# A change to a kernel

A Trainium2 kernel in raw Bass. Each change is traced through the code before it is run; then its result is given, and at the end why.

## The inputs

From the reference program:

~~~python
kernel_name = 'mk_prb_d1_jaxref_r4_42e5b3'
~~~

The reference program's inputs, by name, type and shape:

~~~text
L0_attn_x: float32 [8, 512, 256]
L0_attn_in_proj_w: float32 [512, 256]
L0_attn_in_proj_b: float32 [512]
L0_attn_conv_w: float32 [256, 1, 4]
L0_attn_conv_b: float32 [256]
L0_attn_bc_w: float32 [32, 256]
L0_attn_bc_b: float32 [32]
L0_attn_dt_w: float32 [256, 256]
L0_attn_dt_b: float32 [256]
L0_attn_A_log: float32 [256, 16]
L0_attn_D: float32 [256]
L0_attn_out_w: float32 [256, 256]
L0_attn_out_b: float32 [256]
L0_attn_ln_g: float32 [256]
L0_attn_ln_b: float32 [256]
L0_ffn_rw1: float32 [256, 256]
L0_ffn_rb1: float32 [256]
L0_ffn_rw2: float32 [256, 8]
L0_ffn_rb2: float32 [8]
L0_ffn_we1: float32 [8, 256, 1024]
L0_ffn_be1: float32 [8, 1024]
L0_ffn_we2: float32 [8, 1024, 256]
L0_ffn_be2: float32 [8, 256]
~~~

## The kernel

This version passes the check below. Parts that the changes do not touch are left out, as marked.

~~~python
from contextlib import ExitStack
import concourse.bass as bass
from concourse import mybir
from concourse.alu_op_type import AluOpType as ALU
ACT = mybir.ActivationFunctionType
AX = mybir.AxisListType
F32 = mybir.dt.float32
BF16 = mybir.dt.bfloat16
I32 = mybir.dt.int32
P = 128
B, L, D = 8, 512, 256
KD = D // P
NST, TAPS = 16, 4
E, H, TOPK = 8, 1024, 2
KH = H // P
TOK = B * L
TT = TOK // P
TB = L // P
EPS = 1e-5
MT = TOPK * TOK // P + E - 1
STEPS = 9
assert STEPS * B - 1 == MT
MC = MT + 3
PARTS = 96
BW = H + D
WBUF = 3
assert STEPS % WBUF == 0
C_INB, C_CW, C_CB, C_DTB, C_D, C_AL, C_RB1, C_BCB, NCOL = 0, 4, 12, 14, 16, 18, 50, 52, 53
W_IN, W_BC, W_DT, W_OUT, NW = 0, 512, 608, 864, 1120
K_ID, K_IOTA, K_J, K_128, K_RST, K_TOK, K_PAD, NK = 0, 128, 256, 256 + MC, 288 + MC, 544 + MC, 576 + MC, 577 + MC
def held(eng, value):
    return value if isinstance(value, int) else eng.to_reg(value)
def build(nc, x, cols, rows, wmix, wroute, brows, we1, we2, consts, constb, out):
    ctx = ExitStack()
    with ctx:
        def sb(name, shape, dt=F32):
            return ctx.enter_context(nc.sbuf_tensor(name, shape, dt))
        def sem(name):
            return ctx.enter_context(nc.semaphore(name))
        psum = {n: ctx.enter_context(nc.psum_tensor("ps_" + n, [P, 512], F32))
                for n in ("up0", "up1", "tr0", "tr1", "yx", "bb", "bc", "fr")}
        xn_d = nc.dram_tensor("xn_scratch", [TOK, D], F32, kind="Internal").ap()
        xnt_d = nc.dram_tensor("xnt_scratch", [B * P, KD * L], F32, kind="Internal").ap()
        w1s = sb("w1s", [P, WBUF, KD, H])
        w2 = sb("w2", [P, E, KH, D])
        wm = sb("wm", [P, KD, NW])
        col = sb("col", [P, NCOL])
        dhalf = sb("dhalf", [P, KD])
        aneg = col[:, C_AL:C_AL + KD * NST].rearrange("p (k n) -> p k n", k=KD)
        gam = sb("gam", [P, D])
        ident = sb("ident", [P, P])
        sel = sb("sel", [PARTS, 32], BF16)
        bpart = sb("bpart", [PARTS, BW], BF16)
        bcpart = sb("bcpart", [PARTS, L], BF16)
        bcnext = sb("bcnext", [PARTS, L], BF16)
        te_i = sb("te_i", [P, MC], I32)
        gid = sb("gid", [P, MC], I32)
        sid = sb("sid", [P, MC], I32)
        wslot = sb("wslot", [P, MC])
        gcur = sb("gcur", [P, 1], I32)
        scur = sb("scur", [P, 1], I32)
        stat = sb("stat", [P, TB, 6])
        mv = sb("mv", [P, TB, 2])
        rstd = sb("rstd", [P, TB])
        ring = sb("ring", [P, 2, KD, L])
        da = sb("da", [P, 2, KD, L])
        xx = sb("xx", [P, 2, KD, L])
        xnt, xc = xx[:, 0, :, :], xx[:, 1, :, :]
        gd = sb("gd", [P, 2, KD, L])
        gs, dtt = gd[:, 0, :, :], gd[:, 1, :, :]
        u = sb("u", [P, KD, L])
        xs = sb("xs", [P, KD, L + TAPS - 1])
        sp = sb("sp", [P, KD, L])
        y = sb("y", [P, KD, L])
        xtok = sb("xtok", [P, TB, D])
        xg = sb("xg", [P, D])
        xgt = sb("xgt", [P, KD, P])
        th = sb("th", [P, H])
        ht = sb("ht", [P, WBUF, KH, P])
        bup = bpart[:, 0:H].rearrange("p (e c) -> p e c", c=P)
        yo = sb("yo", [P, D])
        rt_i = sb("rt_i", [P, TB], I32)
        scrap = sb("scrap", [P, 1])
        rt_t = sb("rt_t", [P, TB])
        RSQ = 12
        def rsqrt_part(dve, n, res, var, ti, tf, done, c):
            if n > 0:
                dve.wait_ge(done, c + n)
            if n == 0:
                dve.tensor_scalar(var, var, EPS, None, ALU.add).then_inc(done, 1)
            elif n == 1:
                dve.tensor_single_scalar(ti, var.bitcast(I32), 1, ALU.logical_shift_right).then_inc(done, 1)
            elif n == 2:
                dve.tensor_scalar(res.bitcast(I32), ti, -1.0, float(0x5F3759DF), ALU.mult, ALU.add).then_inc(done, 1)
            elif n % 3 == 0:
                dve.tensor_tensor(tf, res, res, ALU.mult).then_inc(done, 1)
# ... lines 97 to 100 left out
        def rsqrt(dve, res, var, ti, tf, done, c):
            for n in range(RSQ):
                rsqrt_part(dve, n, res, var, ti, tf, done, c)
            dve.wait_ge(done, c + RSQ)
# ... lines 105 to 107 left out
        def flat(a):
            return a.rearrange("p k l -> p (k l)")
# ... lines 110 to 133 left out
        XP = 4
# ... lines 135 to 158 left out
        with nc.Block() as block:
# ... lines 160 to 166 left out
                def store(h, q):
                    sync.wait_ge(s_xn, h * 8 + 4 * q + 4)
                    sync.dma_start(xn_v[h * 2 + q], xnb[q]).then_inc(s_xn_stored[q], 16)
                    sync.wait_ge(s_xt_copied, h * 4 + 2 * q + 2)
                    sync.dma_start(xnt_v[h * 2 + q], xtb[q]).then_inc(s_xt_stored[q], 16)
# ... lines 172 to 190 left out
                def statistics(n):
                    if n % 2 == 0:
                        dve.wait_ge(s_x[n // 2], 16)
                    for t in range(n * TB, n * TB + TB):
                        dve.bn_stats(stat1[:, t, :], xall[:, t, :]).then_inc(s_stats, 1)
                    dve.wait_ge(s_stats, n * TB + TB)
                    for t in range(n * TB, n * TB + TB):
                        dve.bn_aggr(mv1[:, t, :], stat1[:, t, :]).then_inc(s_meanvar, 1)
                def invert(piece):
                    at = slice(piece * 2 * TB, (piece + 1) * 2 * TB)
                    dve.wait_ge(s_meanvar, (piece + 1) * 2 * TB)
                    rsqrt(dve, rstd1[:, at], mv1[:, at, 1], ti1[:, at], tf1[:, at], s_rsqrt, piece * RSQ)
                def norm(h, q):
                    if h > 0:
                        dve.wait_ge(s_xn_stored[q], h * 16)
                        dve.wait_ge(s_turned, (h * 2 + q) * 2 - 2)
                        dve.wait_ge(s_residual, h * 2 + q - 1)
                    for j in range(TB):
                        t = (h * 2 + q) * TB + j
                        dve.tensor_scalar(xnb[q][:, j, :], xall[:, t, :], mv1[:, t, 0:1], rstd1[:, t:t + 1],
                                          ALU.subtract, ALU.mult).then_inc(s_xn, 1)
                def hidden(h, q):
                    for m in range(KD):
                        dve.wait_ge(s_route_tanh, h * 4 + 2 * q + m + 1)
                        dve.scalar_tensor_tensor(rv[q][:, m, :], rt[:, m, :], 1.0, rv[q][:, m, :],
                                                 ALU.add, ALU.mult).then_inc(s_route_hidden, 1)
# ... lines 217 to 242 left out
            def _(pe):
                def turn(h, q):
                    pe.wait_ge(s_xn, h * 8 + 4 * q + 4)
                    pe.wait_ge(s_xt_copied, h * 4 + 2 * q)
                    for k in range(KD):
                        ps = psum[f"up{k}"]
                        for j in range(TB):
                            mm = pe.transpose(ps[:, j * P:(j + 1) * P], xnb[q][:, j, k * P:(k + 1) * P], ident[:, :])
                        mm.then_inc(s_turned, 1)
                def route(h, q):
                    pe.wait_ge(s_xt_copied, h * 4 + 2 * q + 2)
                    pe.wait_ge(s_route_v, h * 4 + 2 * q)
                    for m in range(KD):
                        for k in range(KD):
                            mm = pe.matmul(psum[f"tr{m}"][:, :], wr[:, k, m * P:(m + 1) * P], xtb[q][:, k, :],
                                           start=(k == 0), stop=(k == KD - 1))
                        mm.then_inc(s_route_mm, 1)
                def logits(h, q):
                    pe.wait_ge(s_route_hidden, h * 4 + 2 * q + 2)
                    pe.wait_ge(s_logits, h * 2 + q + 1)
                    for j in range(TB):
                        for k in range(KD):
                            mm = pe.matmul(psum["yx"][:, j * E:(j + 1) * E], rv[q][:, k, j * P:(j + 1) * P],
                                           wr[:, k, 256:264], start=(k == 0), stop=(k == KD - 1))
                    mm.then_inc(s_logits_mm, 1)
# ... lines 268 to 283 left out
            def _(act):
# ... lines 285 to 293 left out
                def copy_xt(h, q):
                    act.wait_ge(s_xt_stored[q], h * 16)
                    for k in range(KD):
                        act.wait_ge(s_turned, h * 4 + 2 * q + k + 1)
                        act.activation(xtb[q][:, k, :], psum[f"up{k}"][:, :], ACT.Copy).then_inc(s_xt_copied, 1)
                def hidden(h, q):
                    act.wait_ge(s_route_hidden, h * 4 + 2 * q)
                    for m in range(KD):
                        act.wait_ge(s_route_mm, h * 4 + 2 * q + m + 1)
                        act.activation(rv[q][:, m, :], psum[f"tr{m}"][:, :], ACT.Identity,
                                       bias=col[:, C_RB1 + m:C_RB1 + m + 1]).then_inc(s_route_v, 1)
                        act.wait_ge(s_route_v, h * 4 + 2 * q + m + 1)
                        act.activation(rt[:, m, :], rv[q][:, m, :], ACT.Tanh, scale=0.5).then_inc(s_route_tanh, 1)
                def copy_logits(h, q):
                    act.wait_ge(s_logits_mm, h * 2 + q + 1)
                    act.activation(logit[:, bass.ts(h * 2 + q, TB), :],
                                   psum["yx"][:, 0:TB * E].rearrange("p (j e) -> p j e", e=E),
                                   ACT.Copy).then_inc(s_logits, 1)
                act.wait_ge(s_const, 48)
# ... lines 313 to 333 left out
        both = th[:, P:2 * P].bitcast(BF16)
        KT = TOPK * TT
# ... lines 336 to 341 left out
        CH = 8
        NCH = KT // CH
        ob = [ring[:, q, :, :].rearrange("p k (a c) -> p (k a) c", c=P) for q in range(2)]
        pair = [a.rearrange("p b k l -> p (b k l)") for a in (da[:, :, :, :], gd[:, :, :, :])]
        oa = [a[:, 2 * CH * MC:3 * CH * MC].rearrange("p (a c) -> p a c", c=MC) for a in pair]
# ... lines 347 to 358 left out
        s_tables = sem("s_tables")
        s_sum = sem("s_sum")
        s_scanned = sem("s_scanned")
        s_a = sem("s_a")
        s_pad = sem("s_pad")
# ... lines 364 to 379 left out
        s_dtx = sem("s_dtx")
        s_y_start = sem("s_y_start")
        s_y_gated = sem("s_y_gated")
        s_out1_ready = sem("s_out1_ready")
        s_out1_read = sem("s_out1_read")
        s_b_spread = sem("s_b_spread")
        s_c_spread = sem("s_c_spread")
        s_times_b = sem("s_times_b")
        s_decay = sem("s_decay")
        s_times_c = sem("s_times_c")
        s_ln_stats = sem("s_ln_stats")
        s_ln_meanvar = sem("s_ln_meanvar")
        s_ln_rsqrt = sem("s_ln_rsqrt")
        s_ln_normed = sem("s_ln_normed")
        s_ln_scaled = sem("s_ln_scaled")
        s_gather_ids = sem("s_gather_ids")
        s_scatter_ids = sem("s_scatter_ids")
        s_gathered = sem("s_gathered")
        s_x_turned = sem("s_x_turned")
        s_x_copied = sem("s_x_copied")
        s_up_ready = sem("s_up_ready")
        s_tanh = sem("s_tanh")
        s_hidden = sem("s_hidden")
        s_down_ready = sem("s_down_ready")
        s_weighed = sem("s_weighed")
        s_scattered = sem("s_scattered")
        CT = KD * (TAPS - 1)
        IN = 8
        NU = NST // IN
        xsv = xs[:, :, TAPS - 1:]
        bcf = sp[0:PARTS, 1, :]
        yx_y, tr_x = psum["yx"][:, 0:D], psum["tr1"][:, 0:D]
        F_G0, F_G1, F_IN0, F_IN1, F_BC, F_DT0, F_DT1, F_OUT = range(5, 13)
        FS = 8
        F_OUT_LAST = F_OUT - 5
        def positive(n):
            return not isinstance(n, int) or n > 0
        with nc.Block() as block:
            @block.sync
            def _(sync):
                def load_xnt(b):
                    sync.wait_ge(s_fr_ready, b * FS - FS + F_G1 + 1)
                    sync.dma_start(xnt, xnt_v[b]).then_inc(s_xnt, 16)
                def load_xtok(b):
                    sync.wait_ge(s_out_rows, (b + B) * 16)
                    sync.dma_start(xtok[:, :, :], xn_v[b]).then_inc(s_xtok, 16)
                for q in range(2):
                    sync.wait_ge(s_xt_stored[q], 16 * B // 2)
                sync.dma_start(xnt, xnt_v[0]).then_inc(s_xnt, 16)
                for e in range(E):
                    if e == E - 1:
                        sync.wait_ge(s_bias_parts, 2)
                    if e == 0:
                        sync.wait_ge(s_out_rows, 16 * B)
                    sync.dma_start(w2[:, e, :, :], we2[e].rearrange("(k p) d -> p k d", p=P)).then_inc(s_w, 16)
                def load_w1(b, i):
                    j, q = b * STEPS + i, i % WBUF
                    e = sync.value_load(te_i[0:1, bass.ds(j, 1)], min_val=0, max_val=E - 1)
                    if positive(b) or i >= WBUF:
                        sync.wait_ge(s_up_ready, j * 2 - 2 * WBUF + 2)
                    sync.dma_start(w1s[:, q, :, :],
                                   we1[bass.ds(e, 1)].rearrange("o (k p) h -> p (o k) h", p=P)).then_inc(s_w1[q], 16)
                def batch(b, first=False, last=False):
                    for i in range(WBUF if first else 0, STEPS - 1 if last else STEPS):
                        load_w1(b, i)
                        if i == 4 and not last:
                            load_xnt(b + 1)
                        if i == 7 and not first:
                            load_xtok(b)
                sync.wait_ge(s_tables, 2)
# ... lines 450 to 457 left out
            def _(pool):
                def gather(j):
                    if positive(j):
                        pool.wait_ge(s_gathered, j * 16)
                    pool.tensor_copy(gcur[:, :], gid[:, bass.ds(j, 1)]).then_inc(s_gather_ids, 1)
                    this, last = held(pool, j + 1), held(pool, j)
                    pool.wait_ge(s_tables, 2)
                    pool.wait_ge(s_gather_ids, this)
                    if positive(j):
                        pool.wait_ge(s_x_turned, last)
                    pool.indirect_dma_start(xg[:, :], None, xn_d[:, :],
                                            bass.IndirectOffsetOnAxis(ap=gcur[:, :], axis=0)).then_inc(s_gathered, 16)
                def scatter(s, b, i):
                    if positive(s):
                        pool.wait_ge(s_scattered, s * 16)
                    if i == 4:
                        pool.wait_ge(s_out_rows, (b + B) * 16)
                    pool.tensor_copy(scur[:, :], sid[:, bass.ds(s, 1)]).then_inc(s_scatter_ids, 1)
                    this = held(pool, s + 1)
                    pool.wait_ge(s_tables, 2)
                    pool.wait_ge(s_scatter_ids, this)
                    pool.wait_ge(s_weighed, this)
                    pool.indirect_dma_start(out[:, :], bass.IndirectOffsetOnAxis(ap=scur[:, :], axis=0), yo[:, :], None,
                                            bounds_check=TOK - 1, oob_is_err=False,
                                            compute_op=ALU.add).then_inc(s_scattered, 16)
                def add_state(b, i, r):
                    g = b * NST + i * NU + r
                    if i == 0 and r == 0:
                        pool.wait_ge(s_y_start, (b + 1) * KD)
                    if positive(g):
                        pool.wait_ge(s_sum, g)
                    pool.wait_ge(s_times_c, g + 1)
                    pool.tensor_tensor(y[:, :, :], y[:, :, :], ring[:, r, :, :], ALU.add).then_inc(s_sum, 1)
                def finish(b):
                    pool.wait_ge(s_ln_normed, (b + 1) * TB)
                    pool.tensor_tensor(xtok[:, :, :], xtok[:, :, :],
                                       gam[:, :].unsqueeze(1).to_broadcast([P, TB, D]), ALU.mult).then_inc(s_ln_scaled, 1)
                def add_out(b, tiles, scaled):
                    pool.wait_ge(s_scattered, tiles * 16)
                    pool.wait_ge(s_ln_scaled, scaled)
                    pool.dma_start(out_v[b], xtok[:, :, :], accum_op=ALU.add).then_inc(s_out_rows, 16)
                def step(b, i, prev=None, last=False):
                    s = b * STEPS + i
                    if i < IN:
                        add_state(b, i, 0)
                    if not (last and i >= STEPS - 4):
                        gather(s + 3)
                    if not (last and i == STEPS - 1):
                        scatter(s, b, i)
                    if i < IN and not (last and i == IN - 1):
                        add_state(b, i, 1)
                    if i == 3 and prev is not None:
                        finish(prev)
                        add_out(prev, s + 1, prev + 1)
                pool.wait_ge(s_bias_in, 48)
                pool.wait_ge(s_const_rows, 48)
                n = [0]
                def link(ins):
                    n[0] += 1
                    ins.then_inc(s_bias_step, 1)
                    pool.wait_ge(s_bias_step, n[0])
                for r in range(3):
                    rows_e = stage1[32 * r:32 * r + E, :]
                    link(pool.tensor_tensor(rows_e, rows_e, rowb[32 * r:32 * r + E, 0:D], ALU.add))
# ... lines 522 to 532 left out
                def weights_in(i, q, first=False):
                    placed, rows_in = held(pool, i * 2 + q - 1), held(pool, i * 2 + q + 1)
                    pool.wait_ge(s_values, 1)
                    if not first:
                        pool.wait_ge(s_placed, placed)
                    pool.wait_ge(s_tile_onehot, rows_in)
# ... lines 539 to 568 left out
            def _(act):
                act.activation(aneg, aneg, ACT.Exp).then_inc(s_a, 1)
                def conv_in(b, m, f):
                    act.wait_ge(s_fr_ready, f + 1)
                    if positive(b):
                        act.wait_ge(s_dt, b)
                    act.activation(xsv[:, m, :], psum["fr"][:, :], ACT.Identity,
                                   bias=col[:, C_INB + m:C_INB + m + 1]).then_inc(s_fr_read, 1)
                    if positive(b):
                        act.wait_ge(s_dtx, b)
                    else:
# ... lines 580 to 584 left out
                def gate_in(b, m, f):
                    if positive(b) and m == 0:
                        act.wait_ge(s_y_gated, b)
                    act.wait_ge(s_fr_ready, f + 1)
                    act.activation(gs[:, m, :], psum["fr"][:, :], ACT.Identity,
                                   bias=col[:, C_INB + KD + m:C_INB + KD + m + 1]).then_inc(s_fr_read, 1)
                    act.wait_ge(s_dt, b + 1)
                    act.wait_ge(s_fr_read, f + 1)
                    act.activation(sp[:, m, :], gs[:, m, :], ACT.Tanh, scale=0.5).then_inc(s_gate_tanh, 1)
                def conv_tanh(b):
                    for m in range(KD):
                        act.wait_ge(s_taps, (b + 1) * CT)
                        act.activation(xsv[:, m, :], xc[:, m, :], ACT.Tanh, scale=0.5).then_inc(s_conv_tanh, 1)
                def bc_in(b, f):
                    if positive(b):
                        act.wait_ge(s_gate, b * KD)
                    else:
                        act.wait_ge(s_link, 1)
                        act.wait_ge(s_bias_step, 3)
                    act.wait_ge(s_fr_ready, f + 1)
                    if positive(b):
                        act.wait_ge(s_bc_taken, b)
                    act.activation(bcf, psum["fr"][0:PARTS, :], ACT.Identity,
                                   bias=col[0:PARTS, C_BCB:C_BCB + 1]).then_inc(s_bc_full, 1)
                    act.activation(bcnext[:, :], psum["fr"][0:PARTS, :], ACT.Identity,
                                   bias=col[0:PARTS, C_BCB:C_BCB + 1]).then_inc(s_fr_read, 1)
                def dt_in(b, m, f):
                    act.wait_ge(s_fr_ready, f + 1)
                    if m == 1:
                        act.wait_ge(s_bc_parts, b * 4 + 4)
                    act.activation(sp[:, m, :], psum["fr"][:, :], ACT.Abs,
                                   bias=col[:, C_DTB + m:C_DTB + m + 1]).then_inc(s_softplus, 1)
                    act.activation(xsv[:, m, :], psum["fr"][:, :], ACT.Identity,
                                   bias=col[:, C_DTB + m:C_DTB + m + 1]).then_inc(s_fr_read, 1)
                def exp_dt(b):
                    act.wait_ge(s_softplus, b * 4 + 2)
                    act.activation(sp[:, :, :], sp[:, :, :], ACT.Exp, scale=-1.0).then_inc(s_softplus, 1)
                def ln_dt(b):
                    act.wait_ge(s_softplus, b * 4 + 3)
                    act.activation(sp[:, :, :], sp[:, :, :], ACT.Ln, bias=1.0).then_inc(s_softplus, 1)
                    act.activation(scrap[:, :], col[:, 0:1], ACT.Exp)
                def start_sum(b):
                    if positive(b):
                        act.wait_ge(s_out1_read, b)
                    else:
                        act.wait_ge(s_tables, 2)
                    for m in range(KD):
                        act.activation(y[:, m, :], xc[:, m, :], ACT.Copy, scale=dhalf[:, m:m + 1]).then_inc(s_y_start, 1)
                def decay(b, i, r):
                    g = b * NST + i * NU + r
                    if i == 0 and r == 0:
                        act.wait_ge(s_dt, b + 1)
                    act.wait_ge(s_scanned, g + 1)
                    for k in range(KD):
                        n = i * NU + r
                        act.activation(da[:, r, k, 1:], dtt[:, k, 1:], ACT.Exp,
                                       scale=aneg[:, k, n:n + 1]).then_inc(s_decay, 1)
                def copy_x(j):
                    act.wait_ge(s_x_turned, j + 1)
                    if positive(j):
                        act.wait_ge(s_up_ready, j * 2)
                    act.activation(xgt[:, :, :], tr_x.rearrange("p (k c) -> p k c", k=KD), ACT.Copy).then_inc(s_x_copied, 1)
                def tanh_h(j, q, h, reused=True):
                    act.wait_ge(s_up_ready, j * 2 + h + 1)
                    if h == 0 and reused:
                        act.wait_ge(s_down_ready, j - WBUF + 1)
                    act.activation(ht[:, q, 4 * h:4 * h + 4, :],
                                   psum[f"up{h}"][:, :].rearrange("p (k c) -> p k c", c=P), ACT.Tanh,
                                   scale=0.5).then_inc(s_tanh, 1)
                def weigh(j):
                    act.wait_ge(s_down_ready, j + 1)
                    if positive(j):
                        act.wait_ge(s_scattered, j * 16)
                    act.activation(yo[:, :], yx_y, ACT.Copy, scale=wslot[:, bass.ds(j, 1)]).then_inc(s_weighed, 1)
                def normalise(b):
                    act.wait_ge(s_ln_shift, b + 1)
                    for j in range(TB):
                        act.activation(xtok[:, j, :], xtok[:, j, :], ACT.Identity, scale=rstd[:, j:j + 1],
                                       bias=rt_t[:, j:j + 1]).then_inc(s_ln_normed, 1)
                def step(b, i, prev=None, last=False):
                    s, f = b * STEPS + i, b * FS
                    prepare = not last
                    if i < IN:
                        decay(b, i, 0)
                    if i == 8 and prepare:
                        ln_dt(b + 1)
                    if not (last and i >= STEPS - 2):
                        for h in range(2):
                            tanh_h(s + 1, (i + 1) % WBUF, h, positive(b) or i + 1 >= WBUF)
                    if i in (0, 1):
                        gate_in(b, i, f + F_G0 + i)
                    if i in (2, 3) and prepare:
                        conv_in(b + 1, i - 2, f + F_IN0 + i - 2)
                    if i == 4 and prepare:
                        conv_tanh(b + 1)
                    if i == 5 and prepare:
                        bc_in(b + 1, f + F_BC)
                    if i in (6, 7) and prepare:
                        dt_in(b + 1, i - 6, f + F_DT0 + i - 6)
                    if i < IN:
                        decay(b, i, 1)
                    if not (last and i >= STEPS - 3):
                        copy_x(s + 2)
                    if not (last and i == STEPS - 1):
                        weigh(s)
                    if i == 2 and prev is not None:
                        normalise(prev)
                    if i == 7 and prepare:
                        exp_dt(b + 1)
                    if i == 8 and prepare:
                        start_sum(b + 1)
# ... lines 696 to 726 left out
            def _(dve):
# ... lines 728 to 731 left out
                def tap(b, m, t):
                    if t == 1:
                        dve.wait_ge(s_tap0, b * KD + m + 1)
                    else:
                        dve.wait_ge(s_taps, b * CT + (TAPS - 1) * m + t - 1)
                    w = C_CW + TAPS * m + t
                    dve.scalar_tensor_tensor(xc[:, m, :], xs[:, m, t:t + L], col[:, w:w + 1], xc[:, m, :],
                                             ALU.mult, ALU.add).then_inc(s_taps, 1)
                def gate(b, m):
                    dve.wait_ge(s_gate_tanh, b * KD + m + 1)
                    dve.scalar_tensor_tensor(gs[:, m, :], sp[:, m, :], 1.0, gs[:, m, :], ALU.add,
                                             ALU.mult).then_inc(s_gate, 1)
                def conv_act(b, m):
                    dve.wait_ge(s_conv_tanh, b * KD + m + 1)
                    dve.scalar_tensor_tensor(xc[:, m, :], xsv[:, m, :], 1.0, xc[:, m, :], ALU.add,
                                             ALU.mult).then_inc(s_conv, 1)
                def bc_parts(b, f):
                    dve.wait_ge(s_bc_full, b + 1)
                    dve.wait_ge(s_fr_read, f + 1)
                    dve.tensor_tensor(bcf, bcf, bcnext[:, :], ALU.subtract).then_inc(s_bc_parts, 1)
                    dve.wait_ge(s_bc_parts, b * 4 + 1)
                    for r in (1, 2):
                        dve.tensor_copy(bcnext[32 * r:32 * r + 32, :], bcf[32 * r:32 * r + 32, :]).then_inc(s_bc_parts, 1)
                    dve.wait_ge(s_bc_parts, b * 4 + 3)
                    dve.tensor_tensor(bcnext[64:96, :], bcf[64:96, :], bcnext[64:96, :], ALU.subtract).then_inc(s_bc_parts, 1)
                def take_bc(b):
                    if positive(b):
                        dve.wait_ge(s_c_spread, b * NST)
                    dve.wait_ge(s_bc_parts, b * 4 + 4)
                    dve.tensor_copy(bcpart[:, :], bcnext[:, :]).then_inc(s_bc_taken, 1)
                def inputs(b):
                    if positive(b):
                        dve.wait_ge(s_decay, b * NST * KD)
                    dve.wait_ge(s_softplus, b * 4 + 4)
                    dve.scalar_tensor_tensor(dtt[:, :, :], xsv, 0.0, sp[:, :, :], ALU.max, ALU.add).then_inc(s_dt, 1)
                    dve.wait_ge(s_dt, b + 1)
                    dve.scalar_tensor_tensor(u[:, :, :], xc, 0.5, dtt[:, :, :], ALU.mult, ALU.mult).then_inc(s_dtx, 1)
                def hidden(j, q, h):
                    dve.wait_ge(s_tanh, j * 2 + h + 1)
                    half = ht[:, q, 4 * h:4 * h + 4, :]
                    dve.scalar_tensor_tensor(half, half, 1.0, psum[f"up{h}"][:, :].rearrange("p (k c) -> p k c", c=P),
                                             ALU.add, ALU.mult).then_inc(s_hidden, 1)
                def times_b(b, i, r):
                    g = b * NST + i * NU + r
                    if i == 0 and r == 0:
                        dve.wait_ge(s_dtx, b + 1)
                    dve.wait_ge(s_b_spread, g + 1)
                    if positive(g - 1):
                        dve.wait_ge(s_sum, g - 1)
                    dve.tensor_tensor(ring[:, r, :, :], u[:, :, :],
                                      psum["bb"][:, :].unsqueeze(1).to_broadcast([P, KD, L]),
                                      ALU.mult).then_inc(s_times_b, 1)
                def scan(b, i, r):
                    g = b * NST + i * NU + r
                    row = ring[:, r, :, :]
                    dve.wait_ge(s_times_b, g + 1)
                    dve.wait_ge(s_decay, g * 2 + 2)
                    dve.tensor_tensor_scan(row.rearrange("p k l -> p (k l)"),
                                           da[:, r, :, :].rearrange("p k l -> p (k l)"),
                                           row.rearrange("p k l -> p (k l)"), 0.0, ALU.mult,
                                           ALU.add).then_inc(s_scanned, 1)
                def times_c(b, i, r):
                    g = b * NST + i * NU + r
                    row = ring[:, r, :, :]
                    dve.wait_ge(s_scanned, g + 3)
                    dve.wait_ge(s_c_spread, g + 1)
                    dve.tensor_tensor(row, row, psum["bc"][:, :].unsqueeze(1).to_broadcast([P, KD, L]),
                                      ALU.mult).then_inc(s_times_c, 1)
                def gated(b):
                    dve.wait_ge(s_sum, (b + 1) * NST)
                    dve.wait_ge(s_gate, (b + 1) * KD)
                    dve.scalar_tensor_tensor(y[:, :, :], y[:, :, :], 0.5, gs[:, :, :], ALU.mult,
                                             ALU.mult).then_inc(s_y_gated, 1)
                def add_xn(b, f):
                    dve.wait_ge(s_xtok, b * 16 + 16)
                    dve.wait_ge(s_fr_ready, f + 1)
                    dve.tensor_tensor(xtok[:, 0:2, :], xtok[:, 0:2, :],
                                      psum["fr"][:, :].rearrange("p (j d) -> p j d", j=2), ALU.add).then_inc(s_fr_read, 1)
                    dve.wait_ge(s_out1_ready, b + 1)
                    dve.tensor_tensor(xtok[:, 2:4, :], xtok[:, 2:4, :],
                                      psum["bc"][:, :].rearrange("p (j d) -> p j d", j=2), ALU.add).then_inc(s_out1_read, 1)
                def statistics(b, j, f):
                    if j == 0:
                        dve.wait_ge(s_fr_read, f + 1)
                        dve.wait_ge(s_out1_read, b + 1)
                    dve.bn_stats(stat[:, j, :], xtok[:, j, :]).then_inc(s_ln_stats, 1)
                def mean_var(b):
                    counted = held(dve, b * TB + TB)
                    dve.wait_ge(s_a, 2)
                    dve.wait_ge(s_ln_stats, counted)
                    for j in range(TB):
                        dve.bn_aggr(mv[:, j, :], stat[:, j, :]).then_inc(s_ln_meanvar, 1)
                def invert(b, n):
                    if n == 0:
                        dve.wait_ge(s_ln_meanvar, b * TB + TB)
                    rsqrt_part(dve, n, rstd[:, :], mv[:, :, 1], rt_i[:, :], rt_t[:, :], s_ln_rsqrt, b * RSQ)
                def shift(b):
                    dve.wait_ge(s_ln_rsqrt, (b + 1) * RSQ)
                    dve.scalar_tensor_tensor(rt_t[:, :], mv[:, :, 0], -1.0, rstd[:, :], ALU.mult,
                                             ALU.mult).then_inc(s_ln_shift, 1)
                def between(b, i, k, prev, prepare):
                    f = b * FS
                    if i == 0 and prev is not None and k in (0, 1, 5, 6):
                        statistics(prev, (0, 1, 5, 6).index(k), prev * FS + F_OUT)
                    if i == 0 and prev is not None and k == 7:
                        mean_var(prev)
                    if i == 1 and prev is not None:
                        invert(prev, k)
                    if i in (2, 3) and prepare and k >= 5:
# ... lines 841 to 843 left out
                def step(b, i, prev=None, last=False):
                    s, f = b * STEPS + i, b * FS
                    prepare = not last
                    more = not (last and i >= STEPS - 2)
                    q = (i + 1) % WBUF
                    if i < IN:
                        times_b(b, i, 0)
                        between(b, i, 0, prev, prepare)
                        scan(b, i, 0)
                        between(b, i, 1, prev, prepare)
                        times_c(b, i, 0)
                        between(b, i, 2, prev, prepare)
                        if more:
                            hidden(s + 1, q, 0)
                        between(b, i, 3, prev, prepare)
                        if more:
                            hidden(s + 1, q, 1)
                        between(b, i, 4, prev, prepare)
                        times_b(b, i, 1)
                        between(b, i, 5, prev, prepare)
                        scan(b, i, 1)
                        between(b, i, 6, prev, prepare)
                        times_c(b, i, 1)
                        between(b, i, 7, prev, prepare)
                    if i in (0, 1):
                        gate(b, i)
                    if i == 1 and prev is not None:
                        for n in range(8, RSQ):
                            invert(prev, n)
                        shift(prev)
                    if i == 5 and prepare:
                        bc_parts(b + 1, f + F_BC)
                    if i == 8 and prepare:
                        take_bc(b + 1)
                        inputs(b + 1)
                        gated(b)
                        hidden(s + 1, q, 0)
                        hidden(s + 1, q, 1)
                        add_xn(b, f + F_OUT)
                steps = [0]
                def link(ins):
                    steps[0] += 1
                    ins.then_inc(s_link, 1)
                    dve.wait_ge(s_link, steps[0])
# ... lines 888 to 920 left out
                dve.wait_ge(s_counts, 2)
                tot = psum["bc"][:, 0:256]
                link(dve.tensor_tensor_scan(incl.rearrange("p e t -> p (e t)"), k_rst, tot, 0.0, ALU.mult, ALU.add))
                link(dve.tensor_tensor(slot, incl, tot.rearrange("p (e t) -> p e t", e=E), ALU.subtract))
# ... lines 925 to 931 left out
                link(dve.tensor_scalar(st128, st, float(P), None, ALU.mult))
                link(dve.tensor_tensor(slot, slot, psum["bb"][:, 0:256].rearrange("p (e t) -> p e t", e=E), ALU.add))
                link(dve.tensor_tensor(slot, slot, st128.unsqueeze(2).to_broadcast([P, E, TT]), ALU.add))
                for k, top in enumerate((top0, top1)):
# ... lines 936 to 949 left out
                def one_hot(i, q, first=False):
                    if not first:
                        dve.wait_ge(s_weights_in, i * 2 + q - 1)
                        dve.wait_ge(s_ids_in[q], i)
                    dve.tensor_tensor(oa[q], k_j.unsqueeze(1).to_broadcast([P, CH, MC]),
                                      af[:, bass.ts(i * 2 + q, CH)].unsqueeze(2).to_broadcast([P, CH, MC]),
                                      ALU.is_equal).then_inc(s_tile_onehot, 1)
                    if not first:
                        dve.wait_ge(s_placed, i * 2 + q - 1)
                    dve.tensor_tensor(ob[q], k_iota.unsqueeze(1).to_broadcast([P, CH, P]),
# ... lines 960 to 972 left out
                bc_parts(0, 2)
                take_bc(0)
                with dve.Fori(1, NCH // 2) as i:
                    one_hot(i, 0)
                    one_hot(i, 1)
                big = nslot_big.rearrange("p (c e) -> p c e", e=E)
                link(dve.tensor_tensor(big, st.unsqueeze(1).to_broadcast([P, MC, E]),
                                       k_j.unsqueeze(2).to_broadcast([P, MC, E]), ALU.is_le))
                link(dve.tensor_reduce(wslot[:, :], big, AX.X, ALU.add))
                link(dve.tensor_scalar(te_i[:, :], wslot[:, :], -1.0, None, ALU.add))
                dve.wait_ge(s_placed, NCH)
                ids = psum["up0"][:, 0:MC]
                link(dve.tensor_scalar(sid[:, :], ids, k_pad, None, ALU.add))
                dve.tensor_scalar(wslot[:, :], psum["up0"][:, MC:2 * MC], 0.5, None, ALU.mult).then_inc(s_tables, 1)
                dve.tensor_scalar(gid[:, :], ids, k_pad, float(TOK - 1), ALU.add, ALU.min).then_inc(s_tables, 1)
                for r in range(2):
                    dve.memset(da[:, r, :, 0], 0.0).then_inc(s_scanned, 1)
                inputs(0)
                for h in range(2):
                    hidden(0, 0, h)
                for i in range(2):
                    step(0, i)
                with dve.Fori(0, B - 1) as b:
                    for i in range(2, STEPS):
                        step(b, i)
                    for i in range(2):
                        step(b + 1, i, prev=b)
                for i in range(2, STEPS - 1):
                    step(B - 1, i, last=True)
                dve.wait_ge(s_times_c, B * NST)
                dve.wait_ge(s_sum, B * NST - 1)
                dve.tensor_tensor(y[:, :, :], y[:, :, :], ring[:, 1, :, :], ALU.add).then_inc(s_sum, 1)
                gated(B - 1)
                add_xn(B - 1, (B - 1) * FS + F_OUT_LAST)
                for j in range(TB):
                    statistics(B - 1, j, (B - 1) * FS + F_OUT_LAST)
                mean_var(B - 1)
                for n in range(RSQ):
                    invert(B - 1, n)
                dve.wait_ge(s_ln_rsqrt, B * RSQ)
                for j in range(TB):
                    dve.tensor_scalar(xtok[:, j, :], xtok[:, j, :], mv[:, j, 0:1], rstd[:, j:j + 1],
                                      ALU.subtract, ALU.mult).then_inc(s_ln_normed, 1)
                for j in range(TB):
                    dve.wait_ge(s_ln_normed, (B - 1) * TB + j + 1)
                    dve.tensor_tensor(xtok[:, j, :], xtok[:, j, :], gam[:, :], ALU.mult).then_inc(s_ln_scaled, 1)
            @block.tensor
            def _(pe):
                def project(at, rows_out, f, src):
                    if positive(f):
                        pe.wait_ge(s_fr_read, f)
                    for k in range(KD):
                        mm = pe.matmul(psum["fr"][0:rows_out, :], wm[:, k, at:at + rows_out], src[:, k, :],
                                       start=(k == 0), stop=(k == KD - 1))
                    mm.then_inc(s_fr_ready, 1)
                def proj_in(b, m, f):
                    if m == 0:
                        pe.wait_ge(s_xnt, b * 16 + 16)
                    project(W_IN + m * P, P, f, xnt)
                def proj_bc(b, f):
                    pe.wait_ge(s_conv, b * KD + KD)
                    project(W_BC, PARTS, f, xc)
                def proj_dt(m, f):
                    project(W_DT + m * P, P, f, xc)
                def proj_out(b, f):
                    pe.wait_ge(s_y_gated, b + 1)
                    pe.wait_ge(s_fr_read, f)
                    for o, (bank, ready) in enumerate((("fr", s_fr_ready), ("bc", s_out1_ready))):
                        for c in range(2):
                            j = 2 * o + c
                            dst = psum[bank][:, c * D:(c + 1) * D]
                            pe.matmul(dst, sel[:, E:E + 1].to_broadcast([PARTS, P]), bpart[:, H:BW],
                                      start=True, stop=False)
                            for k in range(KD):
                                mm = pe.matmul(dst, y[:, k, j * P:(j + 1) * P], wm[:, k, W_OUT:W_OUT + D],
                                               start=False, stop=(k == KD - 1))
                        mm.then_inc(ready, 1)
                def spread_b(b, i, r):
                    g, n = b * NST + i * NU + r, i * NU + r
                    if i == 0 and r == 0:
                        pe.wait_ge(s_bc_taken, b + 1)
                    if positive(g):
                        pe.wait_ge(s_times_b, g)
                    pe.matmul(psum["bb"][:, :], sel[:, n:n + 1].to_broadcast([PARTS, P]), bcpart[:, :],
                              start=True, stop=True).then_inc(s_b_spread, 1)
                def spread_c(b, i, r):
                    g, n = b * NST + i * NU + r, i * NU + r + NST
                    if positive(g):
                        pe.wait_ge(s_times_c, g)
                        if i == 0 and r == 0:
                            pe.wait_ge(s_out1_read, b)
                    pe.matmul(psum["bc"][:, :], sel[:, n:n + 1].to_broadcast([PARTS, P]), bcpart[:, :],
                              start=True, stop=True).then_inc(s_c_spread, 1)
                def turn_x(j):
                    pe.wait_ge(s_gathered, j * 16 + 16)
                    if positive(j):
                        pe.wait_ge(s_x_copied, j)
                    for k in range(KD):
                        mm = pe.transpose(tr_x[:, k * P:(k + 1) * P], xg[:, k * P:(k + 1) * P], ident[:, :])
                    mm.then_inc(s_x_turned, 1)
                def expert(j):
                    return pe.value_load(te_i[0:1, bass.ds(j, 1)], min_val=0, max_val=E - 1)
                def up(b, i, e, h):
                    j, q = b * STEPS + i, i % WBUF
                    if h == 0:
                        pe.wait_ge(s_x_copied, j + 1)
                        pe.wait_ge(s_w1[q], b * (16 * STEPS // WBUF) + 16 * (i // WBUF) + 16)
                    if positive(j):
                        pe.wait_ge(s_hidden, j * 2 - 1 + h)
                    bank = psum[f"up{h}"]
                    pe.matmul(bank[:, :], bup[:, bass.ds(e, 1), :],
                              sel[:, 4 * h:4 * h + 4].unsqueeze(2).to_broadcast([PARTS, 4, P]),
                              start=True, stop=False)
                    for c in range(4):
                        at = (4 * h + c) * P
                        for k in range(KD):
                            mm = pe.matmul(bank[:, c * P:(c + 1) * P], w1s[:, q, k, at:at + P], xgt[:, k, :],
                                           start=False, stop=(c == 3 and k == KD - 1))
                    mm.then_inc(s_up_ready, 1)
                def down(j, q, e, half):
                    if half == 0:
                        if positive(j):
                            pe.wait_ge(s_weighed, j)
                        else:
                            pe.wait_ge(s_w, 16 * E)
                        pe.matmul(yx_y, sel[:, bass.ds(e, 1)].to_broadcast([PARTS, P]), bpart[:, H:BW],
                                  start=True, stop=False)
                    pe.wait_ge(s_hidden, j * 2 + half + 1)
                    for k in range(half * KH // 2, (half + 1) * KH // 2):
                        mm = pe.matmul(yx_y, ht[:, q, k, :], w2[:, bass.ds(e, 1), k, :], start=False, stop=(k == KH - 1))
                    if half == 1:
                        mm.then_inc(s_down_ready, 1)
                def step(b, i, e, e_next, last=False):
                    s, f = b * STEPS + i, b * FS
                    prepare = not last
                    first_layer = not (last and i >= STEPS - 2)
                    second_layer = not (last and i == STEPS - 1)
                    if i < IN:
                        spread_b(b, i, 0)
                    if first_layer:
                        up(b, i + 1, e_next, 0)
                    if i < IN:
                        spread_c(b, i, 0)
                    if i in (0, 1):
                        proj_in(b, KD + i, f + F_G0 + i)
                    if i in (2, 3) and prepare:
                        proj_in(b + 1, i - 2, f + F_IN0 + i - 2)
                    if i in (6, 7) and prepare:
                        proj_dt(i - 6, f + F_DT0 + i - 6)
                    if first_layer:
                        up(b, i + 1, e_next, 1)
                    e_after = None if last and i >= STEPS - 3 else expert(s + 2)
                    if i == 5 and prepare:
                        proj_bc(b + 1, f + F_BC)
                    if second_layer:
                        down(s, i % WBUF, e, 0)
                    if i < IN:
                        spread_b(b, i, 1)
                    if second_layer:
                        if not (last and i >= STEPS - 3):
                            turn_x(s + 2)
                        down(s, i % WBUF, e, 1)
                    if i < IN:
                        spread_c(b, i, 1)
                    if i == 8:
                        proj_out(b, f + (F_OUT_LAST if last else F_OUT))
                    return e_next, e_after
                proj_in(0, 0, 0)
                proj_in(0, 1, 1)
                pe.wait_ge(s_both, 1)
                pe.matmul(psum["bb"][:, 0:256], tri, both, start=True, stop=True).then_inc(s_counts, 1)
                pe.matmul(psum["bc"][:, 0:256], ones, both, start=True, stop=True).then_inc(s_counts, 1)
                def place(i, q, a, first, last):
                    return pe.matmul(psum["up0"][:, 0:2 * MC], ob[q][:, a, :],
                                     ov[q][:, a, :, :].rearrange("p v c -> p (v c)"), start=first, stop=last)
                def chunk(i, q, first, last):
                    pe.wait_ge(s_pos_onehot, i * 2 + q + 1)
                    pe.wait_ge(s_ids_in[q], i + 1)
                    pe.wait_ge(s_weights_in, i * 2 + q + 1)
                    for a in range(CH):
                        mm = place(i, q, a, first and a == 0, last and a == CH - 1)
                    mm.then_inc(s_placed, 1)
                proj_bc(0, 2)
                chunk(0, 0, True, False)
                proj_dt(0, 3)
                chunk(0, 1, False, False)
                proj_dt(1, 4)
                with pe.Fori(1, NCH // 2 - 1) as i:
                    chunk(i, 0, False, False)
                    chunk(i, 1, False, False)
                chunk(NCH // 2 - 1, 0, False, False)
                chunk(NCH // 2 - 1, 1, False, True)
                turn_x(0)
                pe.wait_ge(s_tables, 2)
                e = expert(0)
                pe.wait_ge(s_bias_parts, 2)
                for h in range(2):
                    up(0, 0, e, h)
                turn_x(1)
                e_next = expert(1)
                for i in range(2):
# ... lines 1174 to 1184 left out
_ORDER = ("x", "cols", "rows", "wmix", "wroute", "brows", "we1", "we2", "consts", "constb")
def kernel(**inputs):
# ... lines 1187 to 1191 left out
    def by_part(v):
        return v.reshape(-1, P).T
    def rows_of(w):
        return w.reshape(KD, P, -1).transpose(1, 0, 2)
# ... lines 1196 to 1201 left out
    lay = {
        "x": a["attn_x"].reshape(TOK, D),
        "cols": np.concatenate([by_part(a["attn_in_proj_b"]), a["attn_conv_w"].reshape(KD, P, TAPS).transpose(1, 0, 2).reshape(P, -1),
                                by_part(a["attn_conv_b"]), by_part(a["attn_dt_b"]), by_part(a["attn_D"]),
                                a["attn_A_log"].reshape(KD, P, NST).transpose(1, 0, 2).reshape(P, -1),
                                by_part(a["ffn_rb1"]), by_part(bcb)], axis=1),
        "rows": np.concatenate([a["attn_ln_g"], a["attn_ln_b"], a["ffn_rb2"]]),
# ... lines 1209 to 1218 left out
        np.eye(P, dtype=np.float32), one * p, one * np.arange(MC, dtype=np.float32),
# ... lines 1220 to 1225 left out
    for name in _ORDER:
        v = np.ascontiguousarray(lay[name])
        arrays[f"in_{name}"] = v
        args.append(nc.dram_tensor(f"in_{name}", v.shape, mybir.dt.from_np(v.dtype), kind="ExternalInput").ap())
    res = nc.dram_tensor("out_0", (TOK, D), F32, kind="ExternalOutput").ap()
# ... lines 1231 to 1234 left out
~~~

## The check

Each version is built for the chip and then run in the instruction-level simulator with its race detector on. The run must end, and the outputs must be finite and agree with the reference within bounds. A version can fail by a data race, a semaphore race, a deadlock, NaN or inf, wrong values, a read of memory that it has not written, or a refusal by the build. The simulator fills memory that was never written with NaN and refuses most reads of bytes that still belong to an earlier tile.

## Change 1, to the kernel above

~~~diff
--- before.py
+++ after.py
@@ -24,6 +24,8 @@
 PARTS = 96
 BW = H + D
 WBUF = 3
+RING = 4
+assert NST % RING == 0
 assert STEPS % WBUF == 0
 C_INB, C_CW, C_CB, C_DTB, C_D, C_AL, C_RB1, C_BCB, NCOL = 0, 4, 12, 14, 16, 18, 50, 52, 53
 W_IN, W_BC, W_DT, W_OUT, NW = 0, 512, 608, 864, 1120
@@ -38,7 +40,9 @@
         def sem(name):
             return ctx.enter_context(nc.semaphore(name))
         psum = {n: ctx.enter_context(nc.psum_tensor("ps_" + n, [P, 512], F32))
-                for n in ("up0", "up1", "tr0", "tr1", "yx", "bb", "bc", "fr")}
+                for n in ("up0", "up1", "yx", "bb", "bc", "fr")}
+        drive = ctx.enter_context(nc.psum_tensor("ps_drive", [P, KD, L], F32))
+        psum["tr0"], psum["tr1"] = drive[:, 0, :], drive[:, 1, :]
         xn_d = nc.dram_tensor("xn_scratch", [TOK, D], F32, kind="Internal").ap()
         xnt_d = nc.dram_tensor("xnt_scratch", [B * P, KD * L], F32, kind="Internal").ap()
         w1s = sb("w1s", [P, WBUF, KD, H])
@@ -62,7 +66,7 @@
         stat = sb("stat", [P, TB, 6])
         mv = sb("mv", [P, TB, 2])
         rstd = sb("rstd", [P, TB])
-        ring = sb("ring", [P, 2, KD, L])
+        ring = sb("ring", [P, RING, KD, L])
         da = sb("da", [P, 2, KD, L])
         xx = sb("xx", [P, 2, KD, L])
         xnt, xc = xx[:, 0, :, :], xx[:, 1, :, :]
@@ -408,7 +412,7 @@
         NU = NST // IN
         xsv = xs[:, :, TAPS - 1:]
         bcf = sp[0:PARTS, 1, :]
-        yx_y, tr_x = psum["yx"][:, 0:D], psum["tr1"][:, 0:D]
+        yx_y, tr_x = psum["yx"][:, 0:D], psum["yx"][:, D:2 * D]
         F_G0, F_G1, F_IN0, F_IN1, F_BC, F_DT0, F_DT1, F_OUT = range(5, 13)
         FS = 8
         F_OUT_LAST = F_OUT - 5
@@ -487,7 +491,8 @@
                     if positive(g):
                         pool.wait_ge(s_sum, g)
                     pool.wait_ge(s_times_c, g + 1)
-                    pool.tensor_tensor(y[:, :, :], y[:, :, :], ring[:, r, :, :], ALU.add).then_inc(s_sum, 1)
+                    pool.tensor_tensor(y[:, :, :], y[:, :, :], ring[:, (i * NU + r) % RING, :, :],
+                                       ALU.add).then_inc(s_sum, 1)
                 def finish(b):
                     pool.wait_ge(s_ln_normed, (b + 1) * TB)
                     pool.tensor_tensor(xtok[:, :, :], xtok[:, :, :],
@@ -776,23 +781,24 @@
                     if i == 0 and r == 0:
                         dve.wait_ge(s_dtx, b + 1)
                     dve.wait_ge(s_b_spread, g + 1)
-                    if positive(g - 1):
-                        dve.wait_ge(s_sum, g - 1)
-                    dve.tensor_tensor(ring[:, r, :, :], u[:, :, :],
+                    dve.wait_ge(s_scanned, g + 2)
+                    dve.tensor_tensor(drive[:, :, :], u[:, :, :],
                                       psum["bb"][:, :].unsqueeze(1).to_broadcast([P, KD, L]),
                                       ALU.mult).then_inc(s_times_b, 1)
                 def scan(b, i, r):
                     g = b * NST + i * NU + r
-                    row = ring[:, r, :, :]
+                    row = ring[:, (i * NU + r) % RING, :, :]
                     dve.wait_ge(s_times_b, g + 1)
                     dve.wait_ge(s_decay, g * 2 + 2)
+                    if positive(b) or i * NU + r >= RING:
+                        dve.wait_ge(s_sum, g - RING + 1)
                     dve.tensor_tensor_scan(row.rearrange("p k l -> p (k l)"),
                                            da[:, r, :, :].rearrange("p k l -> p (k l)"),
-                                           row.rearrange("p k l -> p (k l)"), 0.0, ALU.mult,
+                                           drive[:, :, :].rearrange("p k l -> p (k l)"), 0.0, ALU.mult,
                                            ALU.add).then_inc(s_scanned, 1)
                 def times_c(b, i, r):
                     g = b * NST + i * NU + r
-                    row = ring[:, r, :, :]
+                    row = ring[:, (i * NU + r) % RING, :, :]
                     dve.wait_ge(s_scanned, g + 3)
                     dve.wait_ge(s_c_spread, g + 1)
                     dve.tensor_tensor(row, row, psum["bc"][:, :].unsqueeze(1).to_broadcast([P, KD, L]),
@@ -1001,7 +1007,7 @@
                     step(B - 1, i, last=True)
                 dve.wait_ge(s_times_c, B * NST)
                 dve.wait_ge(s_sum, B * NST - 1)
-                dve.tensor_tensor(y[:, :, :], y[:, :, :], ring[:, 1, :, :], ALU.add).then_inc(s_sum, 1)
+                dve.tensor_tensor(y[:, :, :], y[:, :, :], ring[:, RING - 1, :, :], ALU.add).then_inc(s_sum, 1)
                 gated(B - 1)
                 add_xn(B - 1, (B - 1) * FS + F_OUT_LAST)
                 for j in range(TB):
@@ -1124,13 +1130,13 @@
                     e_after = None if last and i >= STEPS - 3 else expert(s + 2)
                     if i == 5 and prepare:
                         proj_bc(b + 1, f + F_BC)
+                    if not (last and i >= STEPS - 3):
+                        turn_x(s + 2)
                     if second_layer:
                         down(s, i % WBUF, e, 0)
                     if i < IN:
                         spread_b(b, i, 1)
                     if second_layer:
-                        if not (last and i >= STEPS - 3):
-                            turn_x(s + 2)
                         down(s, i % WBUF, e, 1)
                     if i < IN:
                         spread_c(b, i, 1)
~~~

### Trace

1. The hunks in order.
- `RING = 4`, with `NST % RING == 0`.
- PSUM: `tr0`, `tr1` leave the dictionary; new `drive` of shape [P, 2, 512] fp32; `tr0`, `tr1` become its two halves.
- `ring` grows from 2 to 4 slots of [KD, L] fp32.
- `tr_x` moves from `tr1` to `psum["yx"][:, 256:512]`, beside `yx_y` at columns 0:256.
- `add_state` reads ring slot `(i*NU+r) % 4`.
- `times_b` writes `drive`, loses the `s_sum` wait, gains `s_scanned >= g+2`; `scan` reads `drive`, writes the ring slot, gains `s_sum >= g-3`; `times_c` takes the new slot.
- The last DVE add reads slot 3.
- On PE, `turn_x(s+2)` moves ahead of `down(s, .., 0)`.

2. Space. PSUM: six one-bank tensors plus `drive` at 2×512×4 = 4096 bytes, two banks: 8 banks as before. SBUF grows by 2×4096 = 8192 bytes per partition. Sum of the printed tensors in bytes: w1s 24576, w2 65536, wm 8960, col 212, dhalf 8, gam 1024, ident 512, sel 64, bpart 2560, bcpart and bcnext 2048, four [P, 74] tables 1184, gcur and scur 8, stat, mv, rstd 144, ring 16384, da, xx, gd 24576, u, sp, y 12288, xs 4120, xtok 4096, xg, xgt, yo 3072, th 4096, ht 12288, small ones 36. Total 187792 bytes, about 183.4 KiB. The Trainium skill's SBUF page gives about 208 KiB usable, so about 24 KiB is spare. Any allocations in the omitted lines cannot be added.

3. Operand legality. `times_b` writes fp32 into PSUM from DVE and has one PSUM input, `bb`. `scan` has one PSUM input, `drive`, with `da` in SBUF. The Trainium skill's PSUM page allows 4-byte DVE writes and at most one PSUM tensor input, so both lines comply. `psum[f"tr{m}"][:, :]` in the first block is one 512-column bank each, provided `drive` starts on a bank, which follows six whole banks.

4. `drive` between `times_b` and `scan`. Two memsets put `s_scanned` at 2, and scan g raises it to g+3. `times_b` g waits for g+2: g=0 needs 2 (memsets), g=1 needs 3 (scan 0 complete), g=127 needs 129 (scan 126). So the overwrite follows the previous reader. `scan` waits `s_times_b >= g+1` for its input. The earlier use as `tr0`/`tr1` is in the previous block. After the move of `tr_x`, no printed line of the second block lets another engine touch these banks.

5. Ring slots. Scan g writes slot g%4, since b×16 is a multiple of 4. Its last reader was `add_state` g-4, which raises `s_sum` to g-3; the new wait is `g - RING + 1` = g-3. g=4 waits 1, g=16 waits 13, g=127 waits 124. For b=0 static, only i = 0, 1 occur, g = 0..3, no wait, fresh slots written whole by the scan. Inside the `Fori` with b=0, i=2 gives g=4, value 1, positive. `times_c` g-4 precedes add g-4 through `s_times_c`. The last add takes g=127, slot 3, matching `RING - 1`. Slots 0 and 1 alias `ob`; scan 0 follows DVE's `wait_ge(s_placed, NCH)`. This part holds.

6. Bank `yx` now has PE writers `turn_x` and `down`, and ACT readers `copy_x` and `weigh`. All span 128 partitions, so all four quadrants. The PSUM page warns that two engines on one bank and quadrant collide even at disjoint columns, and that guards go by bank, not by address. The order in step s:
- PE: `turn_x(s+2)`, `down(s,0)`, `spread_b`, `down(s,1)`.
- ACT: `copy_x(s+2)`, `weigh(s)`.

7. Does the transpose break the `down` accumulation group? In the old position it would have fallen between the two halves. It now precedes the `start=True` matmul of `down(s,0)`, and matmuls complete in program order on PE. Clearing touches bits, not data, so `tr_x` survives the `start=True`. Values are safe on this count.

8. Is `copy_x(s+2)` ordered against `down(s)`? `copy_x(j)` waits `s_x_turned >= j+1` and `s_up_ready >= 2j`. Step 0, j=2: `s_x_turned >= 3`, raised by `turn_x(2)`; `s_up_ready >= 4`, raised by `up(1)` halves 0 and 1, issued before `turn_x(2)`. ACT is thus released when `turn_x(2)` ends. PE's next instructions are `down(0,0)`: it waits `s_w >= 128` and writes `yx_y` with the `start=True` matmul, then waits `s_hidden >= 1` and adds to `yx_y`. Neither involves `s_x_copied`. The waits on `s_x_copied >= 3` are in `up(2,0)` and `turn_x(3)`, both in step 1, after `down(0,1)`. In the other direction `copy_x` does not wait on `s_down_ready`. The ACT instruction ahead of it, `decay(0,0,1)`, waits `s_scanned >= 2` only. So ACT's read of columns 256:512 and PE's writes to columns 0:256 of one bank are unordered. Middle trip s=30: `copy_x(32)` waits 33 and 64, `down(30,0)` waits `s_weighed >= 30` and `s_hidden >= 61`; `weigh(29)` precedes `copy_x(32)` on ACT, which orders nothing between the two. The last such trip is s=68, `copy_x(70)`, with the same gap.

9. Is `turn_x(s+2)` ordered after `weigh(s-1)`? `turn_x(j)` waits `s_gathered >= 16j+16` and `s_x_copied >= j`. Step 1, j=3: `s_x_copied >= 3` comes from `copy_x(2)`, which precedes `weigh(0)` on ACT. `gather(3)` is issued in Pool's step 0, before `scatter(0)` and its `s_weighed >= 1` wait. Indirect route: `up(2,1)` waits `s_hidden >= 4`, from `tanh_h(1, h=1)` in ACT's step 0, ahead of `weigh(0)`. `spread_c` g=2 waits `s_times_c >= 2`, behind scan 1 and `decay` g=1, also ahead of `weigh(0)`. The `s_weighed` wait sits in `down(1,0)`, after the transpose. So `turn_x(3)` may write the bank while `weigh(0)` reads `yx_y`: a second unordered pair.

10. Does the move of `turn_x` deadlock? `turn_x(s+2)` needs `gather(s+2)` from Pool's step s-1, which needs `s_x_turned >= s+2` from PE's step s-1, and `copy_x(s+1)` from ACT's step s-1. Pool's instructions ahead of that gather are `scatter(s-2)`, the adds and, where step s-2 has i = 3, `finish` and `add_out` of the previous batch, all of which depend on PE steps up to s-1. No wait points at `down(s)`, so no cycle arises. The dropped `second_layer` guard is covered: i ≥ 6 in the last batch is excluded anyway.

11. The prologues of ACT and Pool are left out, as are parts of `between` and `conv_in`; steps 8 and 9 rest on printed lines only.

12. Weighing. Space, legality, `drive` and ring counts hold, and no deadlock shows. The missing order between ACT's `copy_x(2)` and PE's `down(0, ..)` on bank `yx` is present on every schedule and is met in step 0; the `weigh(0)` against `turn_x(3)` pair follows in step 1. A build refusal from unseen allocations is possible but unsupported. The forecast is a PSUM bank conflict reported as a data race.

Verdict before the run: it fails with a data race (chance of passing: 7 in 100).

### Result

The version failed with a data race.

~~~text
PsumBankConflict: PSUM bank conflict (core 0): Activation READ(ps_yx) and the earlier PE WRITE(ps_yx) both use PSUM bank 2, partitions 0-31, and nothing orders them: the earlier instruction is PE instruction #292 and engine Activation is only synchronized with PE instructions through #282.
Prior Instruction I-3997 :  PE Matmult out=[dt.float32@ps_yx_set:[[512, 128], [1, 256]]] in=[dt.float32@w2_set:R[PE_tmp_3995][[16384, 128], [1, 256]], dt.float32@ht_set+896:[[3072, 128], [1, 128]]] start_tensor_calc=False stop_tensor_calc=True tile_size=(128, 128) tile_position=(0, 0)  update:S[s_down_ready]++1
Current Instruction I-1954 : ACT Activation wait:S[s_up_ready]>=4 out=[dt.float32@xgt_set:[[256, 128], [1, 256]]] in=[dt.float32@ps_yx_set+256:[[512, 128], [1, 256]], 0, 1, 0] func=ActivationFunctionType.Copy  update:S[s_x_copied]++1
~~~

## Trying a fix

Steps 8 and 9 found this. ACT's I-1954 is `copy_x(2)`; PE's I-3997 is `down(0)`'s last matmul, #292, against #282. PE must wait for `weigh(s-1)` before `turn_x(s+2)`, and for `copy_x(s+2)` before `down(s)`. Both waits around `turn_x` keep the new bank layout.

~~~diff
--- before.py
+++ after.py
@@ -1132,5 +1132,8 @@
                         proj_bc(b + 1, f + F_BC)
                     if not (last and i >= STEPS - 3):
+                        if positive(s):
+                            pe.wait_ge(s_weighed, s)
                         turn_x(s + 2)
+                        pe.wait_ge(s_x_copied, s + 3)
                     if second_layer:
                         down(s, i % WBUF, e, 0)
~~~

The waits close both directions on bank `yx`: weigh, transpose, copy, then down. At s=0 the count 3 names `copy_x(2)`; at s=68 the count 71 names `copy_x(70)`, the last copy. `copy_x(s+2)` precedes `weigh(s)` on ACT and needs only PE work issued earlier, so no printed cycle appears. The left-out ACT prologue, an extra count register on PE, or a hidden later race remain the smaller risks. Chance of passing: 87 in 100.

The patched version passed the check.

The run confirms that the two waits close the reported pair and that no deadlock follows in the simulator; the patched version was not run on a chip. It does not show that the `s_weighed` wait was needed, since no message named that pair and neither wait was tested alone. The patch cures the fault. It gives up any overlap of `down(s)` with `copy_x(s+2)`, and of `turn_x(s+2)` with `weigh(s-1)`.

## Why change 1 failed

The Trainium skill's page "PSUM — Partial Sum Buffer" gives the rule: two engines on one bank and quadrant collide even at disjoint columns, with status 1004 and mostly wrong data for the reader, so a chip is harmed when the two overlap (not run). Before the change, `tr_x` lay in `tr1`, a bank apart from `yx_y`, so these lines needed no wait between `copy_x` and `down`.

The trace in hindsight. Step 8 decided it, and the message bears out its printed waits. On step 2's SBUF total, the build succeeded, which settles space. Step 4's "previous block" ordering rested partly on left-out lines. The patched version keeps `drive`, the four-slot ring and the new place of `turn_x`, which supports steps 3 to 5 and 10 in the simulator. Step 9's pair was not reported, and no run tested it alone; it rests on the printed waits.

To carry over. When a PSUM region moves into free columns of a bank already in use, list every engine's access to that bank and find the waits that order each cross-engine pair sharing a quadrant, since disjoint columns in the same bank and quadrant do not separate them.
